# A change to a kernel

A Trainium2 kernel in Tile. Each change is traced through the code before it is run; then its result is given, and at the end why.

## The inputs

From the reference program:

~~~python
kernel_name = 'mk_xattn_ffn_d1_seqx_r2_36c7b2'
~~~

The reference program's inputs, by name, type and shape:

~~~text
x: float32 [32, 100, 512]
ctx_1024: float32 [32, 722, 512]
L0_xattn_WQ: float32 [512, 512]
L0_xattn_WK: float32 [512, 512]
L0_xattn_WV: float32 [512, 512]
L0_xattn_Wfc: float32 [512, 512]
L0_xattn_bfc: float32 [512]
L0_ffn_gate_w: float32 [16, 512]
L0_ffn_Wg: float32 [16, 1024, 512]
L0_ffn_Wu: float32 [16, 1024, 512]
L0_ffn_Wd: float32 [16, 512, 1024]
L0_ffn_Ws_g: float32 [1024, 512]
L0_ffn_Ws_u: float32 [1024, 512]
L0_ffn_Ws_d: float32 [512, 1024]
~~~

## The kernel

This version passes the check below.

~~~python
from contextlib import ExitStack, nullcontext
import concourse.bass as bass
import concourse.tile as tile
from concourse import mybir
from concourse._compat import with_exitstack
F32 = mybir.dt.float32
FR = mybir.dt.float32r
U32 = mybir.dt.uint32
AF = mybir.ActivationFunctionType
ALU = mybir.AluOpType
AX = mybir.AxisListType
PSUM = bass.MemoryType.PSUM
B, S, D, H, DK = 32, 100, 512, 16, 32
T = B * S
NE, CAP, FF = 16, 12, 1024
NC4 = D // 128
NFC = FF // 128
NSB = 8
SB = T // NSB
TCKW = dict(schedule_with_timeline_sim=True)
FB = dict(x1=6, xn=2, g=2, h=2)
KVB = [2, 2, 3, 3, 3, 3, 3, 3, 3]
KSTART = [sum(KVB[:j]) for j in range(len(KVB))]
KMAX = 384
KS = 1
FC_AT = 9
BUF = dict(cr=4, raw=6, cx=8, x=5, v=2, kk=2, kt=3, vt=2, q=3, p=5, pt=5, y=2, pj=2, sc=1, tr=2)
GROUPS = [3, 2, 2, 3, 3, 3, 3, 3, 3]
GMAX = 384
NSLOT = B * CAP
NST = NSLOT // 128
EPS = 1e-5
NEG = -3.0e38
ISCALE = 1.0 / (DK ** 0.5)
def f32(ap):
    return ap.bitcast(F32)
class Env:
    pass
def mm3(nc, out, terms, first=True, last=True, by_term=False):
    seq = [(t, p) for p in ((0, 0), (0, 1), (1, 0)) for t in terms]
    if by_term:
        seq = [(t, p) for t in terms for p in ((0, 0), (0, 1), (1, 0))]
    n = len(seq)
    for i, (t, (a, b)) in enumerate(seq):
        r = nc.tensor.matmul(out, t[0][a], t[1][b],
                             start=(first and i == 0), stop=(last and i == n - 1))
    return r.ins
def attention(tc, K, F):
    nc = tc.nc
    with ExitStack() as ctx, ExitStack() as kvctx:
        def pool(name, bufs, stack=ctx, **kw):
            return stack.enter_context(tc.tile_pool(name=name, bufs=bufs, **kw))
        wqp = pool("a_wq", 1)
        xn1 = pool("a_xn1", 1)
        ktp = pool("a_kt", BUF["kt"])
        qp = pool("a_q", BUF["q"])
        cst = pool("a_c", 1)
        stp = pool("a_st", 3)
        vp = pool("a_v", BUF["v"])
        pp = pool("a_p", BUF["p"])
        ptp = pool("a_pt", BUF["pt"])
        yp = pool("a_y", BUF["y"])
        wvp = pool("a_wv", 1, kvctx, side="right")
        vtp = pool("a_vt", BUF["vt"], kvctx, side="right")
        raw = pool("a_raw", BUF["raw"], kvctx, side="right")
        wkp = pool("a_wk", 1, kvctx, side="right")
        kkp = pool("a_kk", BUF["kk"], kvctx, side="right")
        crp = pool("a_cr", BUF["cr"], kvctx, side="right")
        cxp = pool("a_cx", BUF["cx"], kvctx, side="right")
        xp = pool("a_x", BUF["x"], kvctx, side="right")
        xnp = [pool("a_xn0", 1, kvctx, side="right"), xn1]
        scctx = ctx.enter_context(ExitStack())
        ps_kv = pool("a_kv", BUF["pj"], space=PSUM)
        ps_sc = pool("a_sc", BUF["sc"], scctx, space=PSUM, side="right")
        ps_ms = pool("a_ms", BUF["tr"], space=PSUM)
        mask = cst.tile([S, S], F32, name="mask")
        WH, WL = [], []
        for w, wpool in enumerate((wkp, wvp, wqp)):
            WH.append(wpool.tile([128, NC4, D], FR, name=f"wh{w}"))
            WL.append(wpool.tile([128, NC4, D], FR, name=f"wl{w}"))
        nsb = K.nsb
        def split(hi, lo, src, eng=None):
            nc.scalar.copy(hi, src)
            (eng or nc.vector).tensor_tensor(lo, src, f32(hi), ALU.subtract)
        def load_w(w, dk):
            r = raw.tile([128, D], F32, name="raw")
            nc.sync.dma_start(r, K.wA[w, :, dk, :])
            return r
        def split_w(w, dk, r):
            split(WH[w][:, dk, :], WL[w][:, dk, :], r)
        def load_wc(w, c):
            r = raw.tile([128, D], F32, name="raw")
            nc.sync.dma_start(r.rearrange("p (d n) -> p d n", d=NC4),
                              K.wA[w, :, :, c * 128:(c + 1) * 128])
            return r
        def split_wc(w, c, r, eng=None):
            cs = slice(c * 128, (c + 1) * 128)
            split(WH[w][:, :, cs], WL[w][:, :, cs], r.rearrange("p (d n) -> p d n", d=NC4), eng)
        cur = {}
        def ctx_load(j, d):
            t0, n = KSTART[j] * 128, KVB[j] * 128
            cr = crp.tile([128, KMAX], F32, name="cr")
            nc.sync.dma_start(cr[:, 0:n], K.ctxT[d, :, t0:t0 + n])
            cur["cr", j, d] = cr
        def ctx_split(j, d, eng=nc.gpsimd):
            n = KVB[j] * 128
            cr = cur.pop(("cr", j, d))
            h = cxp.tile([128, KMAX], FR, name="cxh")
            l = cxp.tile([128, KMAX], FR, name="cxl")
            nc.scalar.copy(h[:, 0:n], cr[:, 0:n])
            eng.tensor_tensor(l[:, 0:n], cr[:, 0:n], f32(h[:, 0:n]), ALU.subtract)
            cur.setdefault(("ch", j), []).append(h)
            cur.setdefault(("cl", j), []).append(l)
        def x_load(sb, b):
            if b == 0:
                cur["xh", sb] = xnp[sb % 2].tile([128, NC4, SB], FR, name="xnh")
                cur["xl", sb] = xnp[sb % 2].tile([128, NC4, SB], FR, name="xnl")
            xt = xp.tile([S, D], F32, name="xt")
            r0 = (sb * 4 + b) * S
            nc.sync.dma_start(xt, K.x[r0:r0 + S, :])
            cur["x", sb, b] = xt
        def x_stats(sb, b):
            st = stp.tile([S, 6], F32, name="bst")
            mv = stp.tile([S, 2], F32, name="mv")
            rs = stp.tile([S, 1], F32, name="rs")
            nc.vector.bn_stats(st, cur["x", sb, b])
            nc.vector.bn_aggr(mv, st)
            nc.gpsimd.tensor_scalar(rs, mv[:, 1:2], EPS, None, ALU.add)
            nc.gpsimd.tensor_tensor(rs, rs, K.nhalf[0:S, 0:1], ALU.pow)
            cur["mv", sb, b] = mv, rs
        def x_norm(sb, b):
            xt = cur["x", sb, b]
            mv, rs = cur["mv", sb, b]
            nc.vector.tensor_scalar(xt, xt, mv[:, 0:1], rs, ALU.subtract, ALU.mult)
        def x_turn(sb, b):
            xt = cur["x", sb, b]
            tp = ps_ms.tile([128, NC4, 128], F32, name="ms")
            for dk in range(NC4):
                nc.tensor.transpose(tp[:, dk, 0:S], xt[:, dk * 128:(dk + 1) * 128],
                                    K.ident[0:S, 0:S])
            cs = slice(b * S, (b + 1) * S)
            split(cur["xh", sb][:, :, cs], cur["xl", sb][:, :, cs], tp[:, :, 0:S])
        def vproj(j, i):
            ps = ps_kv.tile([128, D], F32, name="kv")
            cs = slice(i * 128, (i + 1) * 128)
            ch, cl = cur["ch", j], cur["cl", j]
            mm3(nc, ps, [((ch[d][:, cs], cl[d][:, cs]),
                          (WH[1][:, d, :], WL[1][:, d, :])) for d in range(NC4)],
                by_term=(j == 0))
            return ps
        def vkeep(j, i, ps):
            v = vtp.tile([128, D], F32, name="vt")
            nc.scalar.copy(v, ps)
            t0 = (KSTART[j] + i) * 128
            nc.sync.dma_start(K.vD[t0:t0 + 128, :], v)
        def kproj(j, c):
            n = KVB[j] * 128
            cs = slice(c * 128, (c + 1) * 128)
            ch, cl = cur["ch", j], cur["cl", j]
            pk = ps_kv.tile([128, D], F32, name="kv")
            mm3(nc, pk[:, 0:n], [((WH[0][:, d, cs], WL[0][:, d, cs]),
                                  (ch[d][:, 0:n], cl[d][:, 0:n])) for d in range(NC4)],
                by_term=(j == 0))
            return pk
        def kkeep(j, c, pk):
            t0, n = KSTART[j] * 128, KVB[j] * 128
            kk = kkp.tile([128, KMAX], F32, name="kk")
            nc.scalar.copy(kk[:, 0:n], pk[:, 0:n])
            nc.sync.dma_start(K.kD[:, c, t0:t0 + n], kk[:, 0:n])
        def kload(u):
            sb, c = divmod(u, NC4)
            kt = ktp.tile([128, SB], F32, name="kt")
            nc.sync.dma_start(kt, K.kD[:, c, sb * SB:(sb + 1) * SB])
            cur["k", u] = kt
        def vload(sb):
            v = vp.tile([S, 4, D], F32, name="v")
            nc.sync.dma_start(v, K.vD[sb * SB:(sb + 1) * SB, :].rearrange("(b s) d -> s b d", b=4))
            for b in range(4):
                cur["v", sb, b] = v[:, b, :]
        def qproj(u):
            sb, c = divmod(u, NC4)
            cs = slice(c * 128, (c + 1) * 128)
            nh, nl = cur["xh", sb], cur["xl", sb]
            pq = ps_kv.tile([128, D], F32, name="kv")
            mm3(nc, pq[:, 0:SB], [((WH[2][:, d, cs], WL[2][:, d, cs]),
                                   (nh[:, d, :], nl[:, d, :])) for d in range(NC4)])
            return pq
        def qkeep(u, pq):
            q = qp.tile([128, SB], F32, name="q")
            nc.scalar.copy(q, pq[:, 0:SB])
            cur["q", u] = q
        def scores(u):
            q, kt = cur["q", u], cur["k", u]
            sc = ps_sc.tile([S, 4, D], F32, name="sc")
            for b in range(4):
                cs = slice(b * S, (b + 1) * S)
                for h in range(4):
                    rows = slice(32 * h, 32 * h + 32)
                    nc.tensor.matmul(sc[:, h, cs], q[rows, cs], kt[rows, cs], start=True, stop=True)
            cur["sc", u] = sc
        def sm_max(u, hb):
            sc = cur["sc", u]
            p = pp.tile([S, 2, 4, S], F32, name="p")
            mx = stp.tile([S, 8], F32, name="mx")
            for bb in range(2):
                b = hb * 2 + bb
                cs = slice(b * S, (b + 1) * S)
                for h in range(4):
                    nc.vector.tensor_tensor_reduce(
                        out=p[:, bb, h, :], in0=sc[:, h, cs], in1=mask, scale=ISCALE,
                        scalar=NEG, op0=ALU.add, op1=ALU.max,
                        accum_out=mx[:, bb * 4 + h:bb * 4 + h + 1])
            pv = p.rearrange("p b h k -> p (b h) k")
            cur["p", u, hb] = p, pv, mx
        def sm_sub(u, hb):
            p, pv, mx = cur["p", u, hb]
            nc.gpsimd.tensor_tensor(pv, pv, mx[:, :, None].to_broadcast([S, 8, S]), ALU.subtract)
        def sm_exp(u, hb):
            pv = cur["p", u, hb][1]
            nc.scalar.activation(pv, pv, AF.Exp)
        def sm_sum(u, hb):
            p, pv, mx = cur["p", u, hb]
            sm = stp.tile([S, 8], F32, name="sm")
            nc.vector.tensor_reduce(sm, pv, AX.X, ALU.add)
            nc.vector.reciprocal(sm, sm)
            cur["sm", u, hb] = sm
        def sm_mul(u, hb):
            pv, sm = cur["p", u, hb][1], cur["sm", u, hb]
            nc.gpsimd.tensor_tensor(pv, pv, sm[:, :, None].to_broadcast([S, 8, S]), ALU.mult)
        def p_turn(u, b):
            p = cur["p", u, b // 2][0]
            tp = ps_ms.tile([128, NC4, 128], F32, name="ms")
            for h in range(4):
                nc.tensor.transpose(tp[0:S, h, 0:S], p[:, b % 2, h, :], K.ident[0:S, 0:S])
            cur["tp", u, b] = tp
        def p_keep(u, b):
            pt = ptp.tile([S, 4, S], F32, name="pt")
            nc.scalar.copy(pt, cur["tp", u, b][0:S, :, 0:S])
            cur["pt", u, b] = pt
        def values(u):
            sb, c = divmod(u, NC4)
            ys = ps_ms.tile([128, NC4, 128], F32, name="ms")
            for b in range(4):
                pt, v = cur["pt", u, b], cur["v", sb, b]
                for h in range(4):
                    d0 = c * 128 + 32 * h
                    nc.tensor.matmul(ys[32 * h:32 * h + 32, b, 0:S], v[:, d0:d0 + 32],
                                     pt[:, h, :], start=True, stop=True)
            cur["y", u] = ys
        def y_keep(u):
            sb, c = divmod(u, NC4)
            y = yp.tile([128, SB], F32, name="y")
            nc.scalar.copy(y.rearrange("p (b s) -> p b s", b=4), cur["y", u][:, :, 0:S])
            q = nc.scalar if u == nsb * NC4 - 1 else nc.sync
            q.dma_start(K.yD[c, :, sb * SB:(sb + 1) * SB], y)
        NU = nsb * NC4
        blocks = range(2, len(KVB))
        def prologue():
            nc.gpsimd.dma_start(mask, K.mask)
            wk = [load_wc(0, 0)]
            for d in range(NC4):
                ctx_load(0, d)
            wk += [load_wc(0, c) for c in range(1, NC4)]
            wv = [load_w(1, 0), load_w(1, 1)]
            split_wc(0, 0, wk[0])
            for d in range(NC4):
                ctx_split(0, d, nc.vector)
            wv.append(load_w(1, 2))
            for b in range(2):
                x_load(0, b)
            p0 = kproj(0, 0)
            split_wc(0, 1, wk[1])
            wv.append(load_w(1, 3))
            kkeep(0, 0, p0)
            p0 = kproj(0, 1)
            split_wc(0, 2, wk[2])
            split_wc(0, 3, wk[3])
            for b in range(2, 4):
                x_load(0, b)
            for d in range(NC4):
                ctx_load(1, d)
            wq = [load_wc(2, 0), load_wc(2, 1)]
            kkeep(0, 1, p0)
            p0 = kproj(0, 2)
            split_w(1, 0, wv[0])
            split_w(1, 1, wv[1])
            kkeep(0, 2, p0)
            p0 = kproj(0, 3)
            split_w(1, 2, wv[2])
            x_stats(0, 0)
            split_w(1, 3, wv[3])
            wq += [load_wc(2, 2), load_wc(2, 3)]
            kkeep(0, 3, p0)
            p0 = vproj(0, 0)
            x_norm(0, 0)
            x_stats(0, 1)
            x_stats(0, 2)
            x_norm(0, 1)
            x_stats(0, 3)
            for d in range(NC4):
                ctx_split(1, d, nc.vector)
            x_norm(0, 2)
            x_norm(0, 3)
            vkeep(0, 0, p0)
            p0 = vproj(0, 1)
            split_wc(2, 0, wq[0])
            for d in range(NC4):
                ctx_load(2, d)
            x_load(1, 0)
            vkeep(0, 1, p0)
            for c in range(NC4):
                kkeep(1, c, kproj(1, c))
                if c == 0:
                    for b in range(4):
                        x_turn(0, b)
                if c:
                    split_wc(2, c, wq[c], nc.gpsimd)
                    ctx_split(2, c - 1)
                else:
                    kload(0)
            ctx_load(3, 0)
            vkeep(1, 0, vproj(1, 0))
        with tc.manual_schedule():
            prologue()
            for u in range(NU):
                sb, c = divmod(u, NC4)
                mine, a, back = u < NU, u - 1, u - 2
                a = a if a >= 0 else None
                back = back if back >= 0 else None
                j, ck = divmod(u - KS, NC4)
                j += 2
                kv = mine and j in blocks
                vv = kv and ck < KVB[j]
                jn, d = divmod(u + NC4 - KS, NC4)
                jn += 2
                jl, dl = divmod(u + NC4 + 2 - KS, NC4)
                jl += 2
                xs = mine and sb + 1 < nsb
                end = u - (NU - 3)
                if mine:
                    if u > 0:
                        kload(u)
                    if jl in blocks and (jl, dl) != (3, 0):
                        ctx_load(jl, dl)
                    sn, bn = divmod(u + 5, NC4)
                    if sn < nsb:
                        x_load(sn, bn)
                if FC_AT <= u < FC_AT + NC4:
                    fr = load_w(3, u - FC_AT)
                if u == FC_AT + NC4:
                    F.load_consts()
                if end == 0:
                    F.chunk_load()
                    F.chunk_load()
                if end == 1:
                    pr.add(0)
                    pr.stats(0)
                    pr.rsqrt(0)
                if end == 2:
                    pr.add(2)
                    pr.stats(2)
                    pr.rsqrt(1)
                    pr.store(0)
                if a is not None:
                    scores(a)
                if u - 3 >= 0:
                    y_keep(u - 3)
                if a is not None:
                    sm_max(a, 0)
                    sm_sub(a, 0)
                    sm_max(a, 1)
                    sm_sub(a, 1)
                if end == 0:
                    pr.bias(0)
                if end == 1:
                    pr.bias(1)
                if end == 2:
                    pr.rsqrt(2)
                if mine:
                    qkeep(u, qproj(u))
                if a is not None:
                    sm_exp(a, 0)
                if end == 0:
                    pr.split_y(0)
                if back is not None:
                    p_turn(back, 0)
                    p_turn(back, 1)
                    p_keep(back, 0)
                    p_keep(back, 1)
                if xs:
                    x_stats(sb + 1, c)
                if end == 0:
                    pr.split_y(1)
                if end == 2:
                    pr.norm(1)
                if a is not None:
                    sm_exp(a, 1)
                    sm_sum(a, 0)
                    sm_mul(a, 0)
                if kv:
                    kkeep(j, ck, kproj(j, ck))
                if end == 1:
                    pr.fc(1)
                    pr.norm(0)
                    F.chunk_split(0, 0)
                if end == 2:
                    pr.turn(0)
                    pr.norm(2)
                if mine and c == 1:
                    vload(sb)
                if back is not None:
                    p_turn(back, 2)
                    p_turn(back, 3)
                    p_keep(back, 2)
                    p_keep(back, 3)
                if xs:
                    x_norm(sb + 1, c)
                if a is not None:
                    sm_sum(a, 1)
                    sm_mul(a, 1)
                if end == 0:
                    pr.split_y(2)
                if end == 1:
                    pr.bias(2, nc.vector)
                    pr.add(1)
                    pr.stats(1)
                if mine and jn in blocks:
                    ctx_split(jn, d)
                if FC_AT <= u < FC_AT + NC4:
                    F.fc_split(u - FC_AT, fr)
                if u == 0:
                    vkeep(1, 1, vproj(1, 1))
                if vv:
                    vkeep(j, ck, vproj(j, ck))
                if xs:
                    x_turn(sb + 1, c)
                if end == 0:
                    pr.fc(0)
                if end == 1:
                    pr.fc(2)
                if end == 2:
                    F.chunk_split(0, 1)
                    pr.turn(1)
                if back is not None:
                    values(back)
                if end == -1:
                    kvctx.close()
                    F.open_first()
                    pr = F.prep(0, lambda: ps_kv.tile([128, D], F32, name="kv"),
                                lambda: ps_ms.tile([128, NC4, 128], F32, name="ms"))
                    pr.load_y()
                    for i in range(pr.nt):
                        pr.load_x(i)
            last = NU - 1
            pr.store(1)
            scores(last)
            y_keep(last - 2)
            for hb in range(2):
                sm_max(last, hb)
                sm_sub(last, hb)
            for b in range(4):
                p_turn(last - 1, b)
                p_keep(last - 1, b)
            pr.turn(2)
            values(last - 1)
            for hb in range(2):
                sm_exp(last, hb)
                sm_sum(last, hb)
                sm_mul(last, hb)
                if hb == 0:
                    y_keep(last - 1)
                    pr.logits()
                    F.chunk_split(0, 2)
            pr.store(2)
            F.chunk_split(1)
            scctx.close()
            F.open_gu()
            F.begin(pr.done())
            pr.tokens()
            for b in range(4):
                p_turn(last, b)
                p_keep(last, b)
            F.begun()
            values(last)
            y_keep(last)
class FeedForward:
    def __init__(self, tc, K, top):
        self.tc, self.K, self.nc = tc, K, tc.nc
        self.starts = [sum(GROUPS[:g]) for g in range(len(GROUPS))]
        self.sw, self.raws, self.asked, self.nxt = {}, {}, 0, 0
        self.pend = None
        self.scat = {}
        def pool(name, bufs):
            return top.enter_context(tc.tile_pool(name=name, bufs=bufs, side="right"))
        wfp = pool("f_wf", 1)
        self.wfh = wfp.tile([128, NC4, D], FR, name="wfh")
        self.wfl = wfp.tile([128, NC4, D], FR, name="wfl")
        self.bfc = wfp.tile([128, D], F32, name="bfc")
        self.base = wfp.tile([128, 4], F32, name="base")
        self.gr = wfp.tile([128, NC4, NE], F32, name="gr")
        self.gw = wfp.tile([128, NC4, 64], FR, name="gw")
        self.LG = wfp.tile([128, T // 128, NE], F32, name="LG")
        self.stacks = [top.enter_context(ExitStack()) for _ in range(3)]
    def load_consts(self):
        nc, K, gw, gr = self.nc, self.K, self.gw, self.gr
        nc.sync.dma_start(self.bfc, K.bfc)
        nc.sync.dma_start(self.base, K.base)
        nc.sync.dma_start(gr, K.gwT)
        nc.gpsimd.memset(f32(gw), 0.0)
        nc.scalar.copy(gw[:, :, 0:NE], gr)
        nc.vector.tensor_tensor(gw[:, :, 32:32 + NE], gr, f32(gw[:, :, 0:NE]), ALU.subtract)
    def fc_split(self, d, r):
        nc = self.nc
        nc.scalar.copy(self.wfh[:, d, :], r)
        nc.vector.tensor_tensor(self.wfl[:, d, :], r, f32(self.wfh[:, d, :]), ALU.subtract)
    def pool(self, k, name, bufs, **kw):
        return self.stacks[k].enter_context(
            self.tc.tile_pool(name=name, bufs=bufs, reuse_waits="tile", **kw))
    def open_first(self):
        def pool(name, bufs):
            return self.pool(0, name, bufs, side="right")
        self.stp = pool("f_st", 4)
        self.bigp = pool("f_big", 2)
        self.yp = pool("f_y", 1)
        self.rawp = pool("f_raw", 2)
        self.x1p = pool("f_x1", FB["x1"])
        self.xnp = pool("f_xn", FB["xn"])
        self.wp = [pool("f_w0", 1), pool("f_w1", 1)]
        self.xtp = [pool("f_xt0", 1)]
        self.gp = pool("f_g", FB["g"])
        self.hp = pool("f_h", FB["h"])
    def open_gu(self):
        self.ps_gu = self.pool(1, "f_gu", 3, space=PSUM, side="right")
    def open_rest(self):
        def pool(name, bufs, **kw):
            return self.pool(2, name, bufs, **kw)
        self.wp += [pool(f"f_w{f}", 1) for f in range(2, NFC)]
        self.xtp.append(pool("f_xt1", 1))
        self.cst = pool("f_c", 1)
        self.ps_m = pool("f_m", 2, space=PSUM)
        self.ps_dn = pool("f_dn", 3, space=PSUM)
    def xt_tiles(self):
        p = self.xtp[self.nxt % 2]
        self.nxt += 1
        return (p.tile([128, NC4, GMAX], FR, name="xh"), p.tile([128, NC4, GMAX], FR, name="xl"))
    def chunk_load(self):
        n = self.asked
        if n < NFC * (self.K.ne + 1):
            self.raws[n] = self.rawp.tile([128, 3 * D], F32, name="wraw")
            self.nc.sync.dma_start(self.raws[n], self.K.wE[n // NFC, n % NFC])
            self.asked += 1
    def chunk_split(self, n, part=None):
        nc, f = self.nc, n % NFC
        if n not in self.sw:
            hl = self.wp[f].tile([128, 2, 3 * D], FR, name=f"whl{f}")
            self.sw[n] = hl[:, 0, :], hl[:, 1, :]
        h, l = self.sw[n]
        r = self.raws[n]
        cs = slice(0, 3 * D) if part is None else slice(part * D, (part + 1) * D)
        nc.scalar.copy(h[:, cs], r[:, cs])
        nc.vector.tensor_tensor(l[:, cs], r[:, cs], f32(h[:, cs]), ALU.subtract)
        if part in (None, 2):
            self.chunk_load()
    def prep(self, g, pm=None, pt=None):
        if pm is None:
            pm = lambda: self.ps_m.tile([128, D], F32, name="m")
            pt = lambda: pm().rearrange("p (c t) -> p c t", c=NC4)
        return Prep(self, g, pm, pt)
    def gate_up(self, n, xh, xl, nt):
        return self.hidden(nt, *self.gate_up_mm(n, xh, xl, nt))
    def gate_up_mm(self, n, xh, xl, nt):
        nc, t = self.nc, nt * 128
        wh, wl = self.sw[n]
        pg = self.ps_gu.tile([128, D], F32, name="gu")
        pu = self.ps_gu.tile([128, D], F32, name="gu")
        for o, p in ((0, pg), (D, pu)):
            mm3(nc, p[:, 0:t], [((wh[:, o + d * 128:o + d * 128 + 128],
                                  wl[:, o + d * 128:o + d * 128 + 128]),
                                 (xh[:, d, 0:t], xl[:, d, 0:t])) for d in range(NC4)])
        return pg, pu, wh, wl
    def hidden(self, nt, pg, pu, wh, wl):
        nc, t = self.nc, nt * 128
        g = self.gp.tile([128, GMAX], F32, name="g")
        nc.scalar.activation(g[:, 0:t], pg[:, 0:t], AF.Gelu)
        nc.vector.tensor_tensor(g[:, 0:t], g[:, 0:t], pu[:, 0:t], ALU.mult)
        hh = self.hp.tile([128, GMAX], FR, name="hh")
        hl = self.hp.tile([128, GMAX], FR, name="hl")
        nc.scalar.copy(hh[:, 0:t], g[:, 0:t])
        nc.vector.tensor_tensor(hl[:, 0:t], g[:, 0:t], f32(hh[:, 0:t]), ALU.subtract)
        return hh, hl, wh, wl
    def down(self):
        if not self.pend:
            return
        acc, f, nt, sink, (hh, hl, wh, wl) = self.pend
        self.pend = None
        for i in range(nt):
            cs = slice(i * 128, (i + 1) * 128)
            if f == 0:
                acc.append(self.ps_dn.tile([128, D], F32, name="dn"))
            mm3(self.nc, acc[i], [((hh[:, cs], hl[:, cs]), (wh[:, 2 * D:], wl[:, 2 * D:]))],
                first=(f == 0), last=(f == NFC - 1))
            if f == NFC - 1:
                sink(i, acc[i])
    def begin(self, ready):
        self.ready = {0: ready}
        xh, xl, x1s = ready
        self.started = self.gate_up_mm(0, xh, xl, GROUPS[0])
    def begun(self):
        self.started = self.hidden(GROUPS[0], *self.started)
    def job(self, e, xh, xl, nt, sink, mid, post):
        acc = []
        for f in range(NFC):
            if self.started:
                parts, self.started = self.started, None
            else:
                parts = self.gate_up(e * NFC + f, xh, xl, nt)
            for p in mid.get(f, []):
                p()
            self.down()
            self.pend = acc, f, nt, sink, parts
            for p in post.get(f, []):
                p()
    def run(self):
        self.open_rest()
        ng = len(GROUPS)
        for g, nt in enumerate(GROUPS):
            mid, post = {}, {}
            def at(d, f, *calls):
                d.setdefault(f, []).extend(calls)
            if g == 0:
                for f in range(NFC - 2):
                    at(post, f, lambda f=f: self.chunk_split(f + 2))
            if g + 1 < ng:
                p = self.prep(g + 1)
                at(post, 0, p.load_y, *[lambda i=i: p.load_x(i) for i in range(p.nt)])
                at(post, 1, *[lambda i=i: p.bias(i) for i in range(p.nt)])
                at(post, 1, p.split_y)
                for i in range(p.nt):
                    at(mid, 2 + i, lambda p=p, i=i: p.fc(i))
                    at(post, 2 + i, lambda p=p, i=i: p.ln(i))
                    at(post, 3 + i, lambda p=p, i=i: p.store(i))
                    at(mid, 4 + i, lambda p=p, i=i: p.turn(i))
                at(mid, 7, p.logits)
                at(post, 7, p.tokens)
            if g == ng - 1:
                r = Route(self)
                at(mid, 0, lambda: r.turn(0, 12))
                at(mid, 1, lambda: r.turn(12, 12), lambda: r.turn(24, 1))
                at(post, 1, r.load)
                at(post, 2, *[lambda j=j: r.top(j) for j in range(4)], r.exchange)
                at(mid, 4, r.slots)
                at(post, 4, lambda: self.gather(0, r))
                for i in range(NST):
                    at(mid, 7, lambda i=i: self.gturn(0, i))
                for f in range(1, NFC):
                    at(post, f, lambda f=f: self.chunk_split(NFC + f - 1))
            xh, xl, x1s = self.ready.pop(g)
            self.job(0, xh, xl, nt, self.shared_sink(self.starts[g], x1s), mid, post)
            if g + 1 < ng:
                self.ready[g + 1] = p.done()
            if g + 2 == ng:
                Route.softmax(self)
        self.route = r
        for e in range(self.K.ne):
            mid, post = {}, {}
            if e + 1 < self.K.ne:
                at(post, 0, lambda: self.gather(e + 1, r))
                for i in range(NST):
                    at(mid, 3 + i, lambda i=i: self.gturn(e + 1, i))
                at(post, 0, lambda: self.chunk_split(NFC * (e + 2) - 1))
                for f in range(1, NFC):
                    at(post, f, lambda f=f: self.chunk_split(NFC * (e + 2) + f - 1))
            else:
                at(post, 0, lambda: self.chunk_split(NFC * (e + 2) - 1))
            xh, xl = self.xg
            self.job(e + 1, xh, xl, NST, self.expert_sink(e), mid, post)
        self.down()
    def shared_sink(self, t0, x1s):
        def sink(i, ps):
            self.nc.vector.tensor_tensor(x1s[i], ps, x1s[i], ALU.add)
            self.nc.sync.dma_start(self.K.out[(t0 + i) * 128:(t0 + i + 1) * 128, :], x1s[i])
        return sink
    def gather(self, e, r):
        nc = self.nc
        self.gx = self.bigp.tile([128, NST, D], F32, name="big")
        for j in range(NST):
            i = e * NST + j
            nc.gpsimd.indirect_dma_start(
                out=self.gx[:, j, :], out_offset=None, in_=self.K.xn,
                in_offset=bass.IndirectOffsetOnAxis(ap=r.isl[:, i:i + 1], axis=0))
    def gturn(self, e, j):
        nc = self.nc
        if j == 0:
            self.xg = self.xt_tiles()
        xh, xl = self.xg
        tp = self.ps_m.tile([128, D], F32, name="m")
        for d in range(NC4):
            nc.tensor.transpose(tp[:, d * 128:(d + 1) * 128],
                                self.gx[:, j, d * 128:(d + 1) * 128], self.K.ident)
        tv = tp.rearrange("p (c t) -> p c t", c=NC4)
        cs = slice(j * 128, (j + 1) * 128)
        nc.scalar.copy(xh[:, :, cs], tv)
        nc.vector.tensor_tensor(xl[:, :, cs], tv, f32(xh[:, :, cs]), ALU.subtract)
    def expert_sink(self, e):
        nc, tc, scat, r = self.nc, self.tc, self.scat, self.route
        def sink(j, ps):
            i = e * NST + j
            o = self.x1p.tile([128, D], F32, name="x1")
            nc.scalar.activation(o, ps, AF.Copy, scale=r.wsl[:, i:i + 1])
            ins = nc.gpsimd.indirect_dma_start(
                out=self.K.out, out_offset=bass.IndirectOffsetOnAxis(ap=r.isl[:, i:i + 1], axis=0),
                in_=o, in_offset=None, compute_op=ALU.add).ins
            for x in scat.get(e, []):
                tc.declare_no_dep(ins, x, reason="one expert's slots are different tokens")
            for x in scat.get(e - 1, []):
                tc.add_manual_dep(ins, x.name, mybir.DependencyInfo(
                    mybir.DependencyClass.Sync, mybir.DependencyReason.DATA))
            scat.setdefault(e, []).append(ins)
        return sink
class Prep:
    def __init__(self, F, g, pm, pt):
        self.F, self.pm, self.pt = F, pm, pt
        self.t0, self.nt = F.starts[g], GROUPS[g]
        self.xb, self.ps, self.mv, self.xn = {}, {}, {}, {}
        self.xh = None
    def load_y(self):
        F, n, t0 = self.F, self.nt * 128, self.t0
        self.yr = F.bigp.tile([128, NC4, GMAX], F32, name="big")
        F.nc.sync.dma_start(self.yr[:, :, 0:n],
                            F.K.yD[:, :, t0 * 128:t0 * 128 + n].rearrange("c p t -> p c t"))
    def split_y(self, i=None):
        nc, yr, n = self.F.nc, self.yr, self.nt * 128
        if not i:
            self.yh = self.F.yp.tile([128, NC4, GMAX], FR, name="yh")
            self.yl = self.F.yp.tile([128, NC4, GMAX], FR, name="yl")
        cs = slice(0, n) if i is None else slice(i * 128, (i + 1) * 128)
        nc.scalar.copy(self.yh[:, :, cs], yr[:, :, cs])
        nc.vector.tensor_tensor(self.yl[:, :, cs], yr[:, :, cs], f32(self.yh[:, :, cs]), ALU.subtract)
    def rows(self, i):
        return slice((self.t0 + i) * 128, (self.t0 + i + 1) * 128)
    def load_x(self, i):
        self.xb[i] = self.F.x1p.tile([128, D], F32, name="x1")
        self.F.nc.sync.dma_start(self.xb[i], self.F.K.x[self.rows(i), :])
    def bias(self, i, eng=None):
        (eng or self.F.nc.gpsimd).tensor_tensor(self.xb[i], self.xb[i], self.F.bfc, ALU.add)
    def fc(self, i):
        F, cs = self.F, slice(i * 128, (i + 1) * 128)
        self.ps[i] = self.pm()
        mm3(F.nc, self.ps[i], [((self.yh[:, d, cs], self.yl[:, d, cs]),
                                (F.wfh[:, d, :], F.wfl[:, d, :])) for d in range(NC4)])
    def add(self, i):
        self.F.nc.vector.tensor_tensor(self.xb[i], self.ps.pop(i), self.xb[i], ALU.add)
    def stats(self, i):
        F, nc = self.F, self.F.nc
        st = F.stp.tile([128, 6], F32, name="bst")
        mv = F.stp.tile([128, 2], F32, name="mv")
        nc.vector.bn_stats(st, self.xb[i])
        nc.vector.bn_aggr(mv, st)
        self.mv[i] = mv
    def rsqrt(self, i):
        F, nc = self.F, self.F.nc
        rs = F.stp.tile([128, 1], F32, name="rs")
        nc.gpsimd.tensor_scalar(rs, self.mv[i][:, 1:2], EPS, None, ALU.add)
        nc.gpsimd.tensor_tensor(rs, rs, F.K.nhalf[:, 0:1], ALU.pow)
        self.mv[i] = self.mv[i], rs
    def norm(self, i):
        F, nc = self.F, self.F.nc
        mv, rs = self.mv[i]
        xn = F.xnp.tile([128, D], F32, name="xn")
        nc.vector.tensor_scalar(xn, self.xb[i], mv[:, 0:1], rs, ALU.subtract, ALU.mult)
        self.xn[i] = xn
    def ln(self, i):
        self.add(i)
        self.stats(i)
        self.rsqrt(i)
        self.norm(i)
    def store(self, i):
        self.F.nc.sync.dma_start(self.F.K.xn[self.rows(i), :], self.xn[i])
    def turn(self, i):
        F, nc, cs = self.F, self.F.nc, slice(i * 128, (i + 1) * 128)
        if self.xh is None:
            self.xh, self.xl = F.xt_tiles()
        tv = self.pt()
        for d in range(NC4):
            nc.tensor.transpose(tv[:, d, :], self.xn[i][:, d * 128:(d + 1) * 128], F.K.ident)
        nc.scalar.copy(self.xh[:, :, cs], tv)
        nc.vector.tensor_tensor(self.xl[:, :, cs], tv, f32(self.xh[:, :, cs]), ALU.subtract)
    def logits(self):
        F, nc, n = self.F, self.F.nc, self.nt * 128
        lg = self.pm()
        for t, xx in enumerate((self.xh, self.xl)):
            for d in range(NC4):
                nc.tensor.matmul(lg[0:64, 0:n], F.gw[:, d, :], xx[:, d, 0:n],
                                 start=(t == 0 and d == 0), stop=(t == 1 and d == NC4 - 1))
        lt = F.yp.tile([NE, D], F32, name="so")
        nc.scalar.copy(lt[:, 0:n], lg[32:32 + NE, 0:n])
        nc.vector.tensor_tensor(lt[:, 0:n], lt[:, 0:n], lg[0:NE, 0:n], ALU.add)
        self.lt = lt
    def tokens(self):
        F, nc, nt, t0 = self.F, self.F.nc, self.nt, self.t0
        tk = self.pm()
        for i in range(nt):
            nc.tensor.transpose(tk[:, i * NE:(i + 1) * NE], self.lt[:, i * 128:(i + 1) * 128],
                                F.K.ident[0:NE, 0:NE])
        nc.vector.tensor_copy(F.LG[:, t0:t0 + nt, :],
                              tk[:, 0:nt * NE].rearrange("p (i e) -> p i e", e=NE))
    def done(self):
        return self.xh, self.xl, [self.xb[i] for i in range(self.nt)]
class Route:
    def __init__(self, F):
        self.F, self.nc = F, F.nc
    @staticmethod
    def softmax(F):
        nc, LG, NT = F.nc, F.LG, T // 128
        sm = F.cst.tile([128, 2, NT], F32, name="rsm")
        nc.vector.tensor_reduce(sm[:, 0], LG, AX.X, ALU.max)
        nc.vector.tensor_tensor(LG, LG, sm[:, 0, :, None].to_broadcast([128, NT, NE]), ALU.subtract)
        nc.scalar.activation(LG, LG, AF.Exp)
        nc.vector.tensor_reduce(sm[:, 1], LG, AX.X, ALU.add)
        nc.vector.reciprocal(sm[:, 1], sm[:, 1])
        nc.vector.tensor_tensor(LG, LG, sm[:, 1, :, None].to_broadcast([128, NT, NE]), ALU.mult)
    def turn(self, b0, nb):
        F, nc = self.F, self.nc
        so = F.bigp.tile([128, NC4, GMAX], F32, name="big").rearrange("p c t -> p (c t)")
        for t0 in range(0, nb, 4):
            nt = min(4, nb - t0)
            tb = F.ps_m.tile([128, D], F32, name="m")
            for i in range(nt):
                nc.tensor.transpose(tb[0:NE, i * 128:(i + 1) * 128], F.LG[:, b0 + t0 + i, :],
                                    F.K.ident)
            nc.vector.tensor_copy(so[0:NE, t0 * 128:(t0 + nt) * 128], tb[0:NE, 0:nt * 128])
        nc.sync.dma_start(F.K.sD[:, b0 * 128:(b0 + nb) * 128], so[0:NE, 0:nb * 128])
    def load(self):
        F, nc = self.F, self.nc
        sc = F.bigp.tile([128, NC4, GMAX], F32, name="big")
        self.sv, self.s2 = sc[:, :, 0:S], sc[:, :, S:2 * S]
        nc.sync.dma_start(self.sv, F.K.sD.rearrange("e (b t) -> (e b) t", t=S)
                          .rearrange("(p j) t -> p j t", j=4))
        self.v8 = F.cst.tile([128, 4, 16], F32, name="v8")
        self.i8 = F.cst.tile([128, 4, 16], U32, name="i8")
    def top(self, j):
        nc, v8, i8, sv, s2 = self.nc, self.v8, self.i8, self.sv, self.s2
        nc.vector.max(v8[:, j, 0:8], sv[:, j, :])
        nc.vector.max_index(i8[:, j, 0:8], v8[:, j, 0:8], sv[:, j, :])
        nc.vector.match_replace(s2[:, j, :], v8[:, j, 0:8], sv[:, j, :], -1.0)
        nc.vector.max(v8[:, j, 8:16], s2[:, j, :])
        nc.vector.max_index(i8[:, j, 8:16], v8[:, j, 8:16], s2[:, j, :])
    def exchange(self):
        F, nc = self.F, self.nc
        pk = F.cst.tile([128, 2, 4, CAP], F32, name="pk")
        nc.vector.tensor_copy(pk[:, 0], self.v8[:, :, 0:CAP])
        nc.vector.tensor_copy(pk[:, 1], self.i8[:, :, 0:CAP])
        nc.vector.tensor_tensor(pk[:, 1], pk[:, 1],
                                F.base[:, :, None].to_broadcast([128, 4, CAP]), ALU.add)
        nc.sync.dma_start(F.K.rD.rearrange("t (p s) -> p t s", p=128),
                          pk.rearrange("p t j c -> p t (j c)"))
        self.rr = F.cst.tile([NE * NST, 2, 128], F32, name="rr")
        nc.sync.dma_start(self.rr, F.K.rD.rearrange("t (i l) -> i t l", l=128))
    def slots(self):
        F, nc, n = self.F, self.nc, NE * NST
        ps = F.ps_m.tile([128, D], F32, name="m")
        for t in range(2):
            nc.tensor.transpose(ps[:, t * n:(t + 1) * n], self.rr[:, t, :], F.K.ident[0:n, 0:n])
        self.wsl = F.cst.tile([128, n], F32, name="wsl")
        self.isl = F.cst.tile([128, n], U32, name="isl")
        nc.vector.tensor_copy(self.wsl, ps[:, 0:n])
        nc.vector.tensor_copy(self.isl, ps[:, n:2 * n])
@with_exitstack
def tile_kernel(ctx, tc, x, ctxT, wA, wE, bfc, gwT, ident, mask, base, out):
    nc = tc.nc
    K = Env()
    K.nsb, K.ne = NSB, NE
    K.x, K.ctxT, K.wA, K.wE, K.bfc, K.gwT, K.mask, K.base, K.out = \
        x, ctxT, wA, wE, bfc, gwT, mask, base, out
    dram = ctx.enter_context(tc.tile_pool(name="dram", bufs=1, space=bass.MemoryType.DRAM))
    K.kD = dram.tile([128, NC4, T], F32, name="kD")
    K.vD = dram.tile([T, D], F32, name="vD")
    K.yD = dram.tile([NC4, 128, T], F32, name="yD")
    K.xn = dram.tile([T, D], F32, name="xnD")
    K.sD = dram.tile([NE, T], F32, name="sD")
    K.rD = dram.tile([2, NE * NSLOT], F32, name="rD")
    top = ctx.enter_context(tc.tile_pool(name="top", bufs=1))
    K.ident = top.tile([128, 128], F32, name="ident")
    K.nhalf = top.tile([128, 4], F32, name="nhalf")
    nc.scalar.dma_start(K.ident, ident)
    nc.vector.memset(K.nhalf, -0.5)
    F = FeedForward(tc, K, ctx)
    attention(tc, K, F)
    E = mybir.EngineType
    with tc.manual_schedule(engines={E.PE, E.Activation, E.DVE, E.SP}):
        F.run()
def kernel(**inputs):
    import numpy as np
    import concourse.bacc as bacc
    from concourse.bass_utils import run_bass_kernel_spmd
    g = {k: np.asarray(v) for k, v in inputs.items()}
    a, m = "L0_xattn_", "L0_ffn_"
    def kxm(w):
        return w.T.reshape(NC4, 128, -1).transpose(1, 0, 2)
    def chunks(wg, wu, wd):
        parts = []
        for w in (wg, wu):
            t = w.reshape(NFC, 128, NC4, 128).transpose(0, 3, 2, 1)
            parts.append(t.reshape(NFC, 128, D))
        parts.append(wd.T.reshape(NFC, 128, D))
        return np.concatenate(parts, axis=2)
    wE = [chunks(g[m + "Ws_g"], g[m + "Ws_u"], g[m + "Ws_d"])]
    for e in range(NE):
        wE.append(chunks(g[m + "Wg"][e], g[m + "Wu"][e], g[m + "Wd"][e]))
    ctx = g["ctx_1024"][:, :S]
    rows = np.arange(128)[:, None] * 4 + np.arange(4)[None, :]
    arrays = {
        "x": g["x"].reshape(T, D),
        "ctxT": ctx.reshape(T, NC4, 128).transpose(1, 2, 0),
        "wA": np.stack([kxm(g[a + n]) for n in ("WK", "WV", "WQ", "Wfc")]),
        "wE": np.stack(wE),
        "bfc": np.broadcast_to(g[a + "bfc"], (128, D)),
        "gwT": kxm(g[m + "gate_w"]),
        "ident": np.eye(128, dtype=np.float32),
        "mask": np.where(np.tril(np.ones((S, S), bool)), 0.0, -1e30).astype(np.float32),
        "base": ((rows % B) * S).astype(np.float32),
    }
    arrays = {k: np.ascontiguousarray(v) for k, v in arrays.items()}
    nc = bacc.Bacc("TRN2", target_bir_lowering=False, num_devices=1)
    args = [nc.dram_tensor(k, list(v.shape), F32, kind="ExternalInput").ap() for k, v in arrays.items()]
    args.append(nc.dram_tensor("out_0_dram", [T, D], F32, kind="ExternalOutput").ap())
    with tile.TileContext(nc, **TCKW) as tc:
        tile_kernel(tc, *args)
    r = run_bass_kernel_spmd(nc, [arrays], core_ids=[0])
    return r.results[0]["out_0_dram"].reshape(B, S, D)
~~~

## The check

Each version is built for the chip and then run in the instruction-level simulator with its race detector on. The run must end, and the outputs must be finite and agree with the reference within bounds. A version can fail by a data race, a semaphore race, a deadlock, NaN or inf, wrong values, a read of memory that it has not written, or a refusal by the build. The simulator fills memory that was never written with NaN and refuses most reads of bytes that still belong to an earlier tile. Tile gives a tile its slot at its first write; tiles of one tag take their slots in the order in which the code first writes them, while other ready work may be reordered; a deadlock over slots is found when the kernel is built.

## Change 1, to the kernel above

~~~diff
--- before.py
+++ after.py
@@ -25,7 +25,7 @@
 KS = 1
 FC_AT = 9
 BUF = dict(cr=4, raw=6, cx=8, x=5, v=2, kk=2, kt=3, vt=2, q=3, p=5, pt=5, y=2, pj=2, sc=1, tr=2)
-GROUPS = [3, 2, 2, 3, 3, 3, 3, 3, 3]
+GROUPS = [3, 2, 3, 3, 3, 3, 3, 3, 2]
 GMAX = 384
 NSLOT = B * CAP
 NST = NSLOT // 128
@@ -488,7 +488,7 @@
         self.tc, self.K, self.nc = tc, K, tc.nc
         self.starts = [sum(GROUPS[:g]) for g in range(len(GROUPS))]
         self.sw, self.raws, self.asked, self.nxt = {}, {}, 0, 0
-        self.pend = None
+        self.pend = self.late = None
         self.scat = {}
         def pool(name, bufs):
             return top.enter_context(tc.tile_pool(name=name, bufs=bufs, side="right"))
@@ -545,9 +545,10 @@
         return (p.tile([128, NC4, GMAX], FR, name="xh"), p.tile([128, NC4, GMAX], FR, name="xl"))
     def chunk_load(self):
         n = self.asked
-        if n < NFC * (self.K.ne + 1):
+        if n < NFC * (self.K.ne + 2):
             self.raws[n] = self.rawp.tile([128, 3 * D], F32, name="wraw")
-            self.nc.sync.dma_start(self.raws[n], self.K.wE[n // NFC, n % NFC])
+            e = n // NFC % (self.K.ne + 1)
+            self.nc.sync.dma_start(self.raws[n], self.K.wE[e, n % NFC])
             self.asked += 1
     def chunk_split(self, n, part=None):
         nc, f = self.nc, n % NFC
@@ -622,58 +623,80 @@
                 p()
     def run(self):
         self.open_rest()
-        ng = len(GROUPS)
-        for g, nt in enumerate(GROUPS):
+        ng = len(GROUPS) - 1
+        def at(d, f, *calls):
+            d.setdefault(f, []).extend(calls)
+        for g in range(ng):
             mid, post = {}, {}
-            def at(d, f, *calls):
-                d.setdefault(f, []).extend(calls)
             if g == 0:
                 for f in range(NFC - 2):
                     at(post, f, lambda f=f: self.chunk_split(f + 2))
             if g + 1 < ng:
                 p = self.prep(g + 1)
-                at(post, 0, p.load_y, *[lambda i=i: p.load_x(i) for i in range(p.nt)])
-                at(post, 1, *[lambda i=i: p.bias(i) for i in range(p.nt)])
-                at(post, 1, p.split_y)
+                z = 0
+                if g + 2 == ng:
+                    z = 2
+                    q = Late(self, ng)
+                    at(post, 0, q.split_y)
+                    at(mid, 1, lambda: q.fc(0))
+                    at(mid, 2, lambda: q.fc(1))
+                    for i in range(q.nt):
+                        at(post, 1 + i, lambda q=q, i=i: q.ln(i))
+                        at(post, 2 + i, lambda q=q, i=i: q.store(i))
+                        at(mid, 3 + i, lambda q=q, i=i: q.turn(i))
+                    at(mid, 5, q.logits)
+                    at(post, 5, q.tokens)
+                at(post, z, p.load_y, *[lambda i=i: p.load_x(i) for i in range(p.nt)])
+                at(post, z + 1, *[lambda i=i: p.bias(i) for i in range(p.nt)])
+                at(post, z + 1, p.split_y)
                 for i in range(p.nt):
-                    at(mid, 2 + i, lambda p=p, i=i: p.fc(i))
-                    at(post, 2 + i, lambda p=p, i=i: p.ln(i))
-                    at(post, 3 + i, lambda p=p, i=i: p.store(i))
-                    at(mid, 4 + i, lambda p=p, i=i: p.turn(i))
-                at(mid, 7, p.logits)
-                at(post, 7, p.tokens)
+                    f = min(z + 2 + i, 5)
+                    at(mid, f, lambda p=p, i=i: p.fc(i))
+                    at(post, f, lambda p=p, i=i: p.ln(i))
+                    at(post, f + 1, lambda p=p, i=i: p.store(i))
+                    at(mid, f + 2, lambda p=p, i=i: p.turn(i))
+                if z == 0:
+                    at(mid, 7, p.logits)
+                    at(post, 7, p.tokens)
+            if g + 3 == ng:
+                q = Late(self, ng)
+                at(post, 6, q.load_y)
+                at(post, 7, q.bias)
             if g == ng - 1:
-                r = Route(self)
-                at(mid, 0, lambda: r.turn(0, 12))
-                at(mid, 1, lambda: r.turn(12, 12), lambda: r.turn(24, 1))
-                at(post, 1, r.load)
-                at(post, 2, *[lambda j=j: r.top(j) for j in range(4)], r.exchange)
-                at(mid, 4, r.slots)
-                at(post, 4, lambda: self.gather(0, r))
+                r = self.route = Route(self)
+                at(mid, 0, p.logits)
+                at(post, 0, p.tokens, lambda: Route.softmax(self))
+                at(mid, 1, lambda: r.turn(0, 12))
+                at(mid, 2, lambda: r.turn(12, 12), lambda: r.turn(24, 1))
+                at(post, 2, r.load)
+                at(post, 3, *[lambda j=j: r.top(j) for j in range(4)], r.exchange)
+                at(mid, 5, r.slots)
+                at(post, 5, lambda: self.gather(0, r))
                 for i in range(NST):
                     at(mid, 7, lambda i=i: self.gturn(0, i))
                 for f in range(1, NFC):
                     at(post, f, lambda f=f: self.chunk_split(NFC + f - 1))
             xh, xl, x1s = self.ready.pop(g)
-            self.job(0, xh, xl, nt, self.shared_sink(self.starts[g], x1s), mid, post)
+            self.job(0, xh, xl, GROUPS[g], self.shared_sink(self.starts[g], x1s), mid, post)
             if g + 1 < ng:
                 self.ready[g + 1] = p.done()
-            if g + 2 == ng:
-                Route.softmax(self)
-        self.route = r
         for e in range(self.K.ne):
             mid, post = {}, {}
             if e + 1 < self.K.ne:
                 at(post, 0, lambda: self.gather(e + 1, r))
                 for i in range(NST):
                     at(mid, 3 + i, lambda i=i: self.gturn(e + 1, i))
-                at(post, 0, lambda: self.chunk_split(NFC * (e + 2) - 1))
-                for f in range(1, NFC):
-                    at(post, f, lambda f=f: self.chunk_split(NFC * (e + 2) + f - 1))
             else:
-                at(post, 0, lambda: self.chunk_split(NFC * (e + 2) - 1))
+                at(post, 0, self.late.load)
+            at(post, 0, lambda: self.chunk_split(NFC * (e + 2) - 1))
+            for f in range(1, NFC):
+                at(post, f, lambda f=f: self.chunk_split(NFC * (e + 2) + f - 1))
             xh, xl = self.xg
             self.job(e + 1, xh, xl, NST, self.expert_sink(e), mid, post)
+        q, ne = self.late, self.K.ne
+        xh, xl = self.xg
+        self.job(ne + 1, xh, xl, q.nt, q.sink, {},
+                 {0: [lambda: self.chunk_split(NFC * (ne + 2) - 1)], 5: [q.load_out]})
         self.down()
     def shared_sink(self, t0, x1s):
         def sink(i, ps):
@@ -806,6 +829,48 @@
                               tk[:, 0:nt * NE].rearrange("p (i e) -> p i e", e=NE))
     def done(self):
         return self.xh, self.xl, [self.xb[i] for i in range(self.nt)]
+class Late(Prep):
+    def __init__(self, F, g):
+        if F.late is None:
+            F.late = self
+            m = lambda: F.ps_m.tile([128, D], F32, name="m")
+            super().__init__(F, g, m, lambda: m().rearrange("p (c t) -> p c t", c=NC4))
+        else:
+            self.__dict__ = F.late.__dict__
+    def load_y(self):
+        F = self.F
+        super().load_y()
+        x = F.bigp.tile([128, NC4, GMAX], F32, name="big").rearrange("p c t -> p (c t)")
+        for i in range(self.nt):
+            self.xb[i] = x[:, i * D:(i + 1) * D]
+            F.nc.sync.dma_start(self.xb[i], F.K.x[self.rows(i), :])
+    def bias(self):
+        for i in range(self.nt):
+            super().bias(i)
+    def store(self, i):
+        super().store(i)
+        self.F.nc.sync.dma_start(self.F.K.out[self.rows(i), :], self.xb[i])
+    def tokens(self):
+        super().tokens()
+        n = self.nt * 128
+        for k, t in enumerate((self.xh, self.xl)):
+            self.F.nc.sync.dma_start(self.F.K.xT[k], f32(t[:, :, 0:n]))
+    def load(self):
+        F, n = self.F, self.nt * 128
+        F.xg = F.xt_tiles()
+        for k, t in enumerate(F.xg):
+            F.nc.sync.dma_start(f32(t[:, :, 0:n]), F.K.xT[k])
+    def load_out(self):
+        F = self.F
+        self.o = []
+        for i in range(self.nt):
+            o = F.x1p.tile([128, D], F32, name="x1")
+            F.nc.sync.dma_start(o, F.K.out[self.rows(i), :])
+            self.o.append(o)
+    def sink(self, i, ps):
+        F = self.F
+        F.nc.vector.tensor_tensor(self.o[i], ps, self.o[i], ALU.add)
+        F.nc.sync.dma_start(F.K.out[self.rows(i), :], self.o[i])
 class Route:
     def __init__(self, F):
         self.F, self.nc = F, F.nc
@@ -877,6 +942,7 @@
     K.vD = dram.tile([T, D], F32, name="vD")
     K.yD = dram.tile([NC4, 128, T], F32, name="yD")
     K.xn = dram.tile([T, D], F32, name="xnD")
+    K.xT = dram.tile([2, 128, NC4, GROUPS[-1] * 128], F32, name="xTD")
     K.sD = dram.tile([NE, T], F32, name="sD")
     K.rD = dram.tile([2, NE * NSLOT], F32, name="rD")
     top = ctx.enter_context(tc.tile_pool(name="top", bufs=1))
~~~

### Trace

1. The diff, hunk by hunk.
- `GROUPS` becomes [3,2,3,3,3,3,3,3,2]. The sum is 25, and starts are 0,3,5,8,11,14,17,20,23.
- `self.late = None` is added.
- `chunk_load` now goes up to 8·(ne+2) = 144 chunks, with expert index wrapped modulo 17.
- `run`: the loop covers groups 0..7. Group 8 becomes `Late`. It loads in job 5 and is prepared in job 6. The prep of group 7 is shifted by `z = 2`. Routing moves one slot later inside job 7. Tags touched include "big" (2), "m" (2 PSUM banks), "x1" (6), "xh"/"xl", "xn", "so", "yh"/"yl".
- The expert loop ends with `self.late.load`, and then one more job runs with `q.sink`.
- Class `Late` keeps x in a "big" tile, stores x1 to `out`, stores xh/xl to `K.xT`, and later reads both back.
- `K.xT` is DRAM, [2,128,4,256].

2. Group geometry. `Prep.__init__` uses `F.starts[8] = 23` and nt = 2, so rows run 23·128..25·128 = 3200 = T. In attention, `F.prep(0,...)` still has nt = 3. Indices are in range.

3. Weight chunks. Job 17 uses n = 136..143. For n = 136, `n // NFC % 17` = 17 % 17 = 0, the shared weights. In expert job e = 15, post 0 splits 8·17−1 = 135, and f = 1..7 splits 136..142. The final job splits 8·18−1 = 143 at post 0. `chunk_load` stops at 144. Every chunk is split before its gate_up, so the numbering closes.

4. Names. `Late(self, ng)` in job 5 sets `F.late`; in job 6 the second call shares `__dict__`, so `yr` and `xb` exist. At g = 7, `p` is still prep(7) from the g = 6 trip, and `p.logits` has `xh` because `turn` ran in job 6. `r` is set before the experts, and `self.route` before `expert_sink`. No missing name here.

5. "big" slots. Late `load_y` (job 5, post 6) takes two: yr and x. Prep(6)'s yr was finished by `split_y` at post 1. In job 6, `q.split_y` at post 0 frees yr, and prep(7)'s `load_y` at post 2 takes it. The x tile is last read by the out stores at posts 2 and 3. `r.turn(0,12)` in job 7 at mid 1 finds room. The view is 1536 wide and uses 2·512. No cycle on this tag.

6. "m" slots in job 6: `self.ps_m = self.pool(2, "f_m", 2, space=PSUM)`, so two. Both `Late`'s `m` and prep(7)'s `pm` allocate name "m". Run job 6 by hand, with ng = 8, z = 2, p.nt = GROUPS[7] = 3.
- mid 1 q.fc(0), post 1 q.ln(0): one tile opens and closes.
- mid 2 q.fc(1), post 2 q.ln(1): likewise.
- mid 3, mid 4: q.turn(0), q.turn(1), each read inside the call.
- `f = min(z + 2 + i, 5)` gives f = 4, 5, 5 for i = 0, 1, 2.
- mid 4 also has p.fc(0), closed by p.ln(0) at post 4.

7. Job 6 at f = 5. The `at` calls for q come before those for p. So mid[5] = q.logits, p.fc(1), p.fc(2). post[5] = q.tokens, p.store(0), p.ln(1), p.ln(2). `job` runs mid, then `down`, then post.

8. Do three "m" tiles become live together there? q.logits takes a slot and is read by its own scalar copy and DVE add, both issued inside the call, so it is released. p.fc(1) takes one slot and p.fc(2) the other. The last reader of each is `self.ps.pop(i)` in `add`, called from p.ln(1) and p.ln(2) in post[5]. `down` uses tag "dn" and releases no "m".

9. Then q.tokens calls `super().tokens()`, where `tk = self.pm()`. Its first write is `nc.tensor.transpose(tk[:, ...])` on PE, which needs a slot. Both slots belong to p.fc(1) and p.fc(2). The next instruction on DVE is `nc.vector.tensor_copy(F.LG[...], tk[...])`, which reads those transposes. p.ln(1)'s DVE add, which would free a slot, is written after that copy.

10. Can the scheduler lift the add over the copy? `with tc.manual_schedule(engines={E.PE, E.Activation, E.DVE, E.SP})` wraps `F.run()`. PE and DVE are both in the set, so DVE keeps tensor_copy(tk) before add(1). The cycle is: transpose(tk) waits for the release of p.fc(1)'s tile; that release waits for add(1); add(1) stands behind tensor_copy(tk); tensor_copy(tk) waits for transpose(tk). Nothing breaks it.

11. Is the count different from the code before? Earlier, p.fc(i) sat at mid 2+i with ln at post 2+i, one tile held at a time, and tokens at post 7 had none held. The `min(..., 5)` clamp puts two fc's in one mid, and q.tokens stands ahead of both ln's. With p.nt = 3 both really run, and the cycle occurs on every trip through job 6.

12. Other PSUM tags: gu 3 + m 2 + dn 3 = 8 banks, so there is no spare bank for "m" either.

13. Remaining: `load_out` reads `K.out` on SP after expert 15's three scatters, which `declare_no_dep` leaves mutually unordered. The Trainium skill's DMA page states that two DMAs through one engine are not ordered. `expert_sink` gives each next expert manual edges to all the earlier scatters, but `load_out` gets no such edge. Whether the tracker supplies all three is not printed. This stays a possible race, met only after the build.

14. `K.xT` is written by `f32(t[:, :, 0:n])` in q.tokens and read by `load` in expert 15's job. Shapes are both [128,4,256], and DRAM tile dependencies are tracked. The xh/xl tiles: Late takes one pool of the two while job 6 holds the other (toggle by `nxt`). Prep(7)'s first turn at mid 6 takes job 6's own pool, whose xh is still read by gate_up of f = 6 and f = 7.

15. Does step 14 add a second cycle? nxt values: group 0 takes 0, ... group 6 takes 6, Late 7, prep(7) 8. `xtp[8 % 2]` is pool 0, bufs 1, the pool of group 6. At mid 6 the first `turn` writes xh of prep(7), which must wait for group 6's xh to finish. Its last reader is gate_up of f = 7 on PE. The ACT copy of turn(0) waits for it, and the following ACT Gelu of f = 7 depends on nothing past that copy in PE order, except that `hidden(6)` was already issued. On PE, turn(1) and turn(2) come at mid 7, after gate_up(7)'s matmuls; but those need ps_gu slots freed by `hidden`. Job 6, f = 7 needs two of three gu banks, with f = 6's pair released by `hidden(6)` before mid 6, so gate_up(7) can run. However `hidden(7)`'s Gelu sits behind the copy without being needed by it. This place closes; step 10 does not.

16. Weighing: the "m" cycle of step 10 follows from fixed program orders and a bufs count of 2, holds on every schedule, and is met while slots are assigned, before any simulated access. The possible race on `out` comes behind it. The forecast is a deadlock found at build.

Verdict before the run: it deadlocks (chance of passing: 4 in 100).

### Result

The version deadlocked.

~~~text
DeadlockException: Deadlock detected!
Tile m_9082 (needed by I-9083, InstMatmult from kernel.py::826) is waiting for a slot of tag 'm' (without tag= or offset=, a tile's tag is its name) of pool 'f_m' (bufs=2); all of that tag's slots are held by m_9047, m_9060.
If the tiles on a line above must be live at the same time, raise bufs= for their tag or give some of them another tag.
  line 993, in kernel: with tile.TileContext(nc, **TCKW) as tc:
~~~

## Trying a fix

Steps 9 and 10 already found it. The message's "m" tile at I-9083 is likely the `tk` of `q.tokens`; the holders m_9047 and m_9060 are likely the outputs of `p.fc(1)` and `p.fc(2)`, which fill the two slots of `f_m`. Here `q.tokens` is moved to follow both `ln` calls.

~~~diff
--- before.py
+++ after.py
@@ -646,5 +646,5 @@
                         at(mid, 3 + i, lambda q=q, i=i: q.turn(i))
                     at(mid, 5, q.logits)
-                    at(post, 5, q.tokens)
+                    at(post, 6, q.tokens)
                 at(post, z, p.load_y, *[lambda i=i: p.load_x(i) for i in range(p.nt)])
                 at(post, z + 1, *[lambda i=i: p.bias(i) for i in range(p.nt)])
~~~

At post 6 both adds precede `tk` on DVE, and only the tile of `p.turn(0)` is still held, so `tk` finds a slot. `norm(2)` waits for the transposes of `p.turn(0)`, whose copy waits for the gate matmuls of f = 7; neither wait closes a cycle. `lt` and the token tiles live longer but are not reused before job 7. The main remaining risk is that `load_out` may race with the scatters of expert 15. Chance of passing: 66 in 100.

The patched version passed the check.

The pass confirms that `q.tokens` at post 6 breaks the slot cycle and that no further cycle or race is reported; the patched version was not run on a chip. The patch cures the fault for the check. It gives up only the earlier place of the tokens and of the `K.xT` stores, which still precede the next use of their tiles, and keeps both `fc` calls at step 5. Ending the clamp would leave a slot for `tk` at post 5, but not by itself give a right kernel: it would put `p.turn(2)` at mid 8, and `job` runs only steps 0 to 7.

## Why change 1 failed

The rule comes from the code and the message: with bufs=2 and both slots held, the first write of a third tile of the tag waits for a slot, and the reader that frees one must not stand, on an engine kept in written order, behind an instruction that waits for that first write. `tc.manual_schedule` keeps DVE in that order. The old schedule was protected because each fc tile was closed by its `ln` at the same step, and `tokens` came at 7.

On a chip. The build stops while the instructions are being ordered, so no program exists and nothing reaches a chip.

The trace in hindsight. The forecast was right, and by the true cause. Steps 7 to 10 decided it.
Step 13 is false where it says "manual edges to all the earlier scatters": `scat.get(e - 1, [])` names only the previous expert's, three of them.
The patched version keeps `load_out` and the pool toggling of steps 14 and 15. Its pass shows no race reported on `K.out` and no second slot cycle. Step 13 left the tracker's edges open as unprinted.

To carry over. When a change moves calls between the steps of a software pipeline, list per step, in written order, which tiles of each tag are open and where their last reader stands on a manually ordered engine. Compare that count with bufs before each new first write; where all slots are held, check that the reader that frees one does not wait, through any engine's order, for the new tile.
